# A change to a kernel

A Trainium2 kernel in Tile for eight cores. Each change is traced through the code before it is run; then its result is given, and at the end why.

## The inputs

From the reference program:

~~~python
kernel_name = 'mk_vit_tower_d1_tok_img2048_r4_e84625'
_drawn_inputs = setup_float32
def setup_float32(seed: int=0):
    np.random.seed(seed)
    _w = jnp.asarray
    def _rec_inputs():
        import jax
        import jax.numpy as jnp
        _rk = jax.random.key(0)
        x = -0.00178296 + 0.498989 * jax.random.normal(jax.random.fold_in(_rk, 1), (32, 256, 64, 2), jnp.float32)
        return x
    x = _rec_inputs()
    def _L0_tok_setup():
        import jax, jax.numpy as jnp
        import numpy as np
        H, N, CCH, LLEN = (256, 64, 1, 512)
        key = jax.random.key(0)
        k1, k2 = jax.random.split(key, 2)
        log_dt = jax.random.uniform(k1, (H,), jnp.float32, float(np.log(0.001)), float(np.log(0.1)))
        C = 0.5 * jax.random.normal(k2, (CCH, H, N, 2), jnp.float32)
        log_w_real = jnp.full((H, N), float(np.log(0.5)), jnp.float32)
        w_imag = jnp.broadcast_to(np.pi * jnp.arange(N, dtype=jnp.float32), (H, N)) + jnp.zeros((H, N), jnp.float32)
        return {'C': C, 'log_dt': log_dt, 'log_w_real': log_w_real, 'w_imag': w_imag, 'L': LLEN}
    _L0_tok_all = _L0_tok_setup()
    _L0_tok_in = {k: v for k, v in _L0_tok_all.items() if k in ('log_dt', 'log_w_real', 'w_imag')}
    del _L0_tok_all
    def _L0_attn_setup():
        import jax, jax.numpy as jnp
        import numpy as np
        key = jax.random.key(0)
        B, C, N = (8, 64, 512)
        x = jax.random.normal(key, (B, C, N), dtype=jnp.float32)
        return {'x': x}
    _L0_attn_all = _L0_attn_setup()
    _L0_attn_in = {k: v for k, v in _L0_attn_all.items() if k in ()}
    del _L0_attn_all
    def _L0_ffn_setup():
        import jax, jax.numpy as jnp
        import numpy as np
        B, S, D, E, FF, TOPK = (4, 512, 512, 8, 128, 2)
        key = jax.random.key(0)
        k0, k1, k2, k3, k4 = jax.random.split(key, 5)
        x = jax.random.normal(k0, (B, S, D), dtype=jnp.float32)
        router_w = jax.random.normal(k1, (E, D), dtype=jnp.float32) * 0.02
        w1 = jax.random.normal(k2, (E, D, FF), dtype=jnp.float32) * 0.02
        w2 = jax.random.normal(k3, (E, FF, D), dtype=jnp.float32) * 0.02
        w3 = jax.random.normal(k4, (E, D, FF), dtype=jnp.float32) * 0.02
        return {'x': x, 'router_w': router_w, 'w1': w1, 'w2': w2, 'w3': w3}
    _L0_ffn_all = _L0_ffn_setup()
    _L0_ffn_in = {k: v for k, v in _L0_ffn_all.items() if k in ('router_w', 'w1', 'w2', 'w3')}
    del _L0_ffn_all
    return {'x': x, 'L0_tok_log_dt': _L0_tok_in['log_dt'], 'L0_tok_log_w_real': _L0_tok_in['log_w_real'], 'L0_tok_w_imag': _L0_tok_in['w_imag'], 'L0_ffn_router_w': _L0_ffn_in['router_w'], 'L0_ffn_w1': _L0_ffn_in['w1'], 'L0_ffn_w2': _L0_ffn_in['w2'], 'L0_ffn_w3': _L0_ffn_in['w3']}
def setup_float32(seed=0):
    import zlib
    import numpy as np
    out = dict(_drawn_inputs(seed))
    spreads = {'L0_tok_log_w_real': (-0.6931471824645996, 0.2)}
    factors = {'L0_ffn_router_w': 3.686, 'L0_ffn_w1': 3.312, 'L0_ffn_w2': 3.242, 'L0_ffn_w3': 3.251}
    for name, (base, spread) in spreads.items():
        noise = np.random.default_rng([zlib.crc32(name.encode()), seed]).standard_normal(out[name].shape)
        drawn = base * np.exp(spread * noise) if base else spread * noise
        out[name] = jnp.asarray(drawn.astype(out[name].dtype))
    for name, factor in factors.items():
        out[name] = (out[name] * factor).astype(out[name].dtype)
    return out
def setup_inputs():
    return {k: jnp.asarray(v).astype(jnp.bfloat16) for k, v in setup_float32(0).items()}
~~~

## The kernel

This version passes the check below.

~~~python
import math
from contextlib import ExitStack
import numpy as np
import ml_dtypes
from concourse import mybir
from concourse.kernels.custom_comms.operand import get_peer_info
from concourse.libnrt import ArmIdentity
F32 = mybir.dt.float32
F16 = mybir.dt.float16
BF = mybir.dt.bfloat16
OP = mybir.AluOpType
AF = mybir.ActivationFunctionType
AX = mybir.AxisListType
G8 = [list(range(8))]
M8 = ("core_a", "core_b", "hbm")
HS = 64.0
SD = 2048.0
MAGIC = 12582912.0
TW = 2.0 * math.pi * (1 - 2e-5)
EPS = 1e-5
def input_shard_spec():
    return {
        "x": (None, M8, None, None),
        "L0_tok_log_dt": (M8,),
        "L0_tok_log_w_real": (M8, None),
        "L0_tok_w_imag": (M8, None),
    }
def _consts():
    c = np.zeros((128, 40), np.float32)
    c[:, 0:4] = (1, 128, 256, 384)
    c[:, 4:20] = np.arange(16)
    c[:, 20:28] = 16 * np.arange(8)
    off1 = np.where(np.arange(128) < 64, 0.25, 0.0)
    off2 = np.where(np.arange(128) < 64, 0.5, 0.25)
    c[:, 28] = off1
    c[:, 29] = off2
    c[:, 30] = TW * off1
    c[:, 31] = TW * off2
    c[:, 32] = TW * 0.25
    c[:, 33] = np.where(np.arange(128) < 64, 1.0, -1.0)
    c[:, 34:36] = -0.5
    return c
def _peer(arm, r):
    want = arm.logical - arm.logical % 8 + r
    for k in range(8):
        b = ArmIdentity(int(arm) - int(arm) % 8 + k, n=128)
        if b.logical == want:
            return b
    raise ValueError(r)
def kernel(tc, ins, outs):
    nc = tc.nc
    V, S, T, P = nc.vector, nc.scalar, nc.tensor, nc.gpsimd
    out = outs[0]
    x = ins["x"]
    cst_d = nc.inline_tensor(_consts(), name="cst_tab")
    idb_d = nc.inline_tensor(np.eye(128).astype(ml_dtypes.bfloat16), name="idb_tab")
    idh_d = nc.inline_tensor(np.eye(128).astype(np.float16), name="idh_tab")
    pid = nc.sync.partition_id()
    with (
        tc.sbuf_pool(name="const", bufs=1) as cp,
        tc.sbuf_pool(name="at", bufs=2) as ap,
        tc.psum_pool(name="ps", bufs=1) as pp,
        ExitStack() as stack,
    ):
        def bank(name):
            return pp.tile([128, 512], F32, name=name, tag="bank", bufs=8)
        def tp(name, dt=F16):
            return pp.tile([128, 1024], dt, name=name, tag="bank", bufs=8)
        cst = cp.tile([128, 40], F32, name="cst")
        idb = cp.tile([128, 128], BF, name="idb")
        idh = cp.tile([128, 128], F16, name="idh")
        recvg = [cp.tile([128, 8, 32, 2, 4], F16, name=f"recv{g}") for g in range(2)]
        recv = [recvg[b // 2][:, :, :, b % 2, :] for b in range(4)]
        w13 = cp.tile([128, 2, 8, 4, 128], BF, name="w13")
        w2 = cp.tile([128, 8, 512], BF, name="w2")
        rwn = cp.tile([8, 512], BF, name="rwn")
        rwT = cp.tile([128, 4, 8], F16, name="rwT")
        with tc.sbuf_pool(name="s1", bufs=1) as sp:
            ldb = sp.tile([128, 32], BF, name="ldb")
            lw2 = sp.tile([32, 2, 64], BF, name="lw2")
            wi2 = sp.tile([32, 2, 64], BF, name="wi2")
            xb = sp.tile([128, 8, 64, 2], BF, name="xb")
            dum = sp.tile([128, 2], F32, name="dum")
            V.memset(dum[:], 0.0)
            S.activation(dum[:, 0:1], dum[:, 1:2], AF.Exp)
            nc.sync.dma_start(out=lw2[:], in_=ins["L0_tok_log_w_real"][:, :].unsqueeze(1).to_broadcast([32, 2, 64]))
            nc.scalar.dma_start(out=idb[:], in_=idb_d[:, :])
            nc.sync.dma_start(out=wi2[:], in_=ins["L0_tok_w_imag"][:, :].unsqueeze(1).to_broadcast([32, 2, 64]))
            nc.scalar.dma_start(out=ldb[:], in_=ins["L0_tok_log_dt"][:].unsqueeze(0).to_broadcast([128, 32]))
            nc.sync.dma_start(out=cst[:], in_=cst_d[:, :])
            xr = x.rearrange("(s b) (q h) n r -> b q s (h n r)", b=4, q=4)
            for b in range(4):
                (nc.sync if b % 2 else nc.scalar).dma_start(
                    out=xb[32 * b : 32 * b + 32, :, :, :].rearrange("p h n r -> p (h n r)"),
                    in_=xr[b],
                )
            nc.sync.dma_start(out=idh[:], in_=idh_d[:, :])
            nc.sync.dma_start(out=rwn[:], in_=ins["L0_ffn_router_w"][:, :])
            for m, k in enumerate(("L0_ffn_w1", "L0_ffn_w3")):
                nc.sync.dma_start(
                    out=w13[:, m, :, :, :].rearrange("p e c f -> p e (c f)"),
                    in_=ins[k].rearrange("e (p c) f -> p e (c f)", c=4),
                )
            nc.sync.dma_start(out=w2[:], in_=ins["L0_ffn_w2"].rearrange("e f d -> f e d"))
            pt = tp("pt", BF)
            T.transpose(pt[:, 0:32], lw2[:].rearrange("h a n -> h (a n)"), idb[0:32, 0:32])
            T.transpose(pt[:, 32:64], wi2[:].rearrange("h a n -> h (a n)"), idb[0:32, 0:32])
            dt = sp.tile([128, 32], F32, name="dt")
            ww = sp.tile([128, 2, 32], F32, name="ww")
            wr, wi = ww[:, 0, :], ww[:, 1, :]
            S.activation(wr, pt[:, 0:32], AF.Exp)
            S.activation(dt[:], ldb[:], AF.Exp)
            V.tensor_copy(wi, pt[:, 32:64])
            ph = sp.tile([128, 32], F32, name="ph")
            tmp = sp.tile([128, 32], F32, name="tmp")
            na = sp.tile([128, 32], F32, name="na")
            ts = sp.tile([128, 2, 32, 4], F32, name="ts")
            es = sp.tile([128, 32, 4], F32, name="es")
            t = sp.tile([128, 32, 24], F32, name="t")
            ee = sp.tile([128, 32, 24], F32, name="ee")
            dn = sp.tile([128, 32], F32, name="dn")
            t2 = sp.tile([128, 32], F32, name="t2")
            kk = sp.tile([128, 32], F32, name="kk")
            lsm = cst[:, 0:4].unsqueeze(1).to_broadcast([128, 32, 4])
            lbg = cst[:, 4:28].unsqueeze(1).to_broadcast([128, 32, 24])
            V.scalar_tensor_tensor(na[:], wr, -1.0, dt[:], OP.mult, OP.mult)
            V.scalar_tensor_tensor(ph[:], wi, 1.0 / (2 * math.pi), dt[:], OP.mult, OP.mult)
            P.tensor_tensor(es[:], na[:].unsqueeze(2).to_broadcast([128, 32, 4]), lsm, OP.mult)
            P.tensor_tensor(ee[:], na[:].unsqueeze(2).to_broadcast([128, 32, 24]), lbg, OP.mult)
            V.tensor_scalar(tmp[:], ph[:], MAGIC, MAGIC, OP.add, OP.subtract)
            V.tensor_tensor(ph[:], ph[:], tmp[:], OP.subtract)
            S.activation(es[:], es[:], AF.Exp)
            last_exp = S.activation(ee[:], ee[:], AF.Exp)
            V.tensor_tensor(ts[:, 1, :, :], ph[:].unsqueeze(2).to_broadcast([128, 32, 4]), lsm, OP.mult)
            V.tensor_scalar(ts[:, 0, :, :], ts[:, 1, :, :], 0.25, None, OP.add)
            ys = sp.tile([128, 2, 32, 4], F32, name="ys")
            V.tensor_scalar(ys[:], ts[:], MAGIC, None, OP.add)
            V.scalar_tensor_tensor(ys[:], ys[:], MAGIC, ts[:], OP.subtract, OP.subtract)
            sin0 = S.activation(ys[:], ys[:], AF.Sin, scale=-TW)
            tc.add_manual_dep(
                sin0.ins, last_exp.ins.name,
                mybir.DependencyInfo(mybir.DependencyClass.NoSync, mybir.DependencyReason.DATA),
                reason="one table set at a time",
            )
            V.tensor_tensor(t[:], ph[:].unsqueeze(2).to_broadcast([128, 32, 24]), lbg, OP.mult)
            P.tensor_tensor(dn[:], wr, wr, OP.mult)
            P.tensor_tensor(t2[:], wi, wi, OP.mult)
            P.tensor_tensor(dn[:], dn[:], t2[:], OP.add)
            def trig(name, lo, hi, off, bias):
                n = hi - lo
                y = sp.tile([128, 32, n], F32, name="y_" + name)
                if off is None:
                    V.tensor_scalar(y[:], t[:, :, lo:hi], MAGIC, None, OP.add)
                else:
                    V.tensor_scalar(y[:], t[:, :, lo:hi], off, MAGIC, OP.add, OP.add)
                V.scalar_tensor_tensor(y[:], y[:], MAGIC, t[:, :, lo:hi], OP.subtract, OP.subtract)
                if bias is None:
                    i = S.activation(y[:], y[:], AF.Sin, scale=-TW)
                else:
                    i = S.activation(y[:], y[:], AF.Sin, scale=-TW, bias=bias)
                tc.add_manual_dep(
                    i.ins, sin0.ins.name,
                    mybir.DependencyInfo(mybir.DependencyClass.NoSync, mybir.DependencyReason.DATA),
                    reason="small angles first",
                )
                return y
            V.reciprocal(kk[:], dn[:])
            V.tensor_scalar(kk[:], kk[:], -2.0 * SD, None, OP.mult)
            rb = trig("rb", 0, 16, 0.25, cst[:, 32:33])
            q1 = trig("t1", 16, 24, cst[:, 28:29], cst[:, 30:31])
            rz = sp.tile([128, 2, 32, 4], F32, name="rz")
            a1 = sp.tile([128, 32], F32, name="a1")
            p1 = sp.tile([128, 2, 32], F32, name="p1")
            p2 = sp.tile([128, 2, 32], F32, name="p2")
            gg = sp.tile([128, 2, 32, 4], F32, name="gg")
            s1 = sp.tile([128, 2, 32, 3], F32, name="s1")
            s2 = sp.tile([128, 2, 32, 3], F32, name="s2")
            V.tensor_tensor(rz[:], ys[:], es[:].unsqueeze(1).to_broadcast([128, 2, 32, 4]), OP.mult)
            V.tensor_scalar(a1[:], rz[:, 0, :, 0], -1.0, None, OP.add)
            V.tensor_tensor(p1[:], ww[:], a1[:].unsqueeze(1).to_broadcast([128, 2, 32]), OP.mult)
            V.tensor_tensor(p2[:], ww[:], rz[:, 1:2, :, 0].to_broadcast([128, 2, 32]), OP.mult)
            V.tensor_tensor(p1[:, 0, :], p1[:, 0, :], p2[:, 1, :], OP.subtract)
            V.tensor_tensor(p1[:, 1, :], p1[:, 1, :], p2[:, 0, :], OP.add)
            V.tensor_tensor(gg[:, :, :, 0], p1[:], kk[:].unsqueeze(1).to_broadcast([128, 2, 32]), OP.mult)
            V.tensor_tensor(s1[:], rz[:, :, :, 1:4], gg[:, 0:1, :, 0:1].to_broadcast([128, 2, 32, 3]), OP.mult)
            V.tensor_tensor(s2[:], rz[:, :, :, 1:4], gg[:, 1:2, :, 0:1].to_broadcast([128, 2, 32, 3]), OP.mult)
            V.tensor_tensor(gg[:, 0, :, 1:4], s1[:, 0, :, :], s2[:, 1, :, :], OP.subtract)
            V.tensor_tensor(gg[:, 1, :, 1:4], s1[:, 1, :, :], s2[:, 0, :, :], OP.add)
            ca = sp.tile([128, 32, 4, 2], F16, name="ca")
            cb = sp.tile([128, 32, 4, 2], F16, name="cb")
            S.activation(ca[:], gg[:, 0, :, :].unsqueeze(3).to_broadcast([128, 32, 4, 2]), AF.Identity, scale=cst[:, 33:34])
            V.tensor_scalar(cb[:], gg[:, 1, :, :].unsqueeze(3).to_broadcast([128, 32, 4, 2]), -1.0, None, OP.mult)
            ib = trig("ib", 0, 16, None, None)
            q2 = trig("t2", 16, 24, cst[:, 29:30], cst[:, 31:32])
            rbh = sp.tile([128, 32, 16], F16, name="rbh")
            ibh = sp.tile([128, 32, 16], F16, name="ibh")
            t1d = sp.tile([128, 32, 8, 2], F16, name="t1d")
            t2d = sp.tile([128, 32, 8, 2], F16, name="t2d")
            eb, ea = ee[:, :, 0:16], ee[:, :, 16:24]
            V.tensor_tensor(rbh[:], rb[:], eb, OP.mult)
            V.tensor_tensor(
                t1d[:], q1[:].unsqueeze(3).to_broadcast([128, 32, 8, 2]), ea.unsqueeze(3).to_broadcast([128, 32, 8, 2]), OP.mult
            )
            V.tensor_tensor(ibh[:], ib[:], eb, OP.mult)
            V.tensor_tensor(
                t2d[:], q2[:].unsqueeze(3).to_broadcast([128, 32, 8, 2]), ea.unsqueeze(3).to_broadcast([128, 32, 8, 2]), OP.mult
            )
            xt = sp.tile([128, 4, 32, 8], BF, name="xt")
            xs = sp.tile([128, 4, 32, 8], BF, name="xs")
            for r, dst in ((0, xt), (1, xs)):
                px = tp("px", BF)
                for h in range(8):
                    for q in range(2):
                        T.transpose(px[64 * q : 64 * q + 64, 128 * h : 128 * h + 128], xb[:, h, :, q ^ r], idb[:])
                S.activation(
                    dst[:].rearrange("p b (q h) s -> p h b q s", q=4),
                    px[:].rearrange("p (h b q s) -> p h b q s", h=8, b=4, q=4),
                    AF.Copy,
                )
            v1 = sp.tile([128, 32, 128], F16, name="v1")
            v2 = sp.tile([128, 32, 128], F16, name="v2")
            d1 = sp.tile([128, 4, 32, 32], F16, name="d1")
            d2 = sp.tile([128, 4, 32, 32], F16, name="d2")
            def vprod(k):
                hs = slice(8 * k, 8 * k + 8)
                for dst, td, bb in ((v1, t1d, rbh), (v2, t2d, ibh)):
                    V.tensor_tensor(
                        dst[:, hs, :].rearrange("p h (a b t) -> p h a b t", a=8, t=2),
                        td[:, hs, :, :].unsqueeze(3).to_broadcast([128, 8, 8, 8, 2]),
                        bb[:, hs, :].rearrange("p h (b t) -> p h b t", t=2).unsqueeze(2).to_broadcast([128, 8, 8, 8, 2]),
                        OP.mult,
                    )
            def dprod(eng, dst, src, co, b):
                eng.tensor_tensor(
                    dst[:, b, :, :].rearrange("p h (a s t) -> p h a s t", a=4, t=2),
                    src[:, b, :, :].rearrange("p h (s t) -> p h s t", t=2).unsqueeze(2).to_broadcast([128, 32, 4, 4, 2]),
                    co[:].unsqueeze(3).to_broadcast([128, 32, 4, 4, 2]),
                    OP.mult,
                )
            for b in range(2):
                dprod(V, d1, xt, ca, b)
                dprod(V, d2, xs, cb, b)
            for b in range(2, 4):
                dprod(P, d1, xt, ca, b)
                dprod(P, d2, xs, cb, b)
            for k in range(4):
                vprod(k)
            rt = tp("rt", BF)
            for c in range(4):
                T.transpose(rt[:, c * 8 : c * 8 + 8], rwn[:].rearrange("e (p c) -> e c p", c=4)[:, c, :], idb[0:8, 0:8])
            S.activation(rwT[:].rearrange("p a b -> p (a b)"), rt[:, 0:32], AF.Copy)
            snd = [sp.tile([128, 8, 32, 2, 4], F16, name=f"snd{g}") for g in range(2)]
            with tc.collective(replica_groups=G8, shared_outs=[r[:] for r in recvg], sems=2) as cc:
                for g in range(2):
                    for k in range(4):
                        hp = bank("hp")
                        for j in range(8):
                            h = 8 * k + j
                            o = hp[:, 64 * j : 64 * j + 64]
                            for i, (vt, dd) in enumerate(((v1, d1), (v1, d2), (v2, d1), (v2, d2))):
                                T.matmul(o, vt[:, h, :], dd[:, 2 * g : 2 * g + 2, h, :], start=(i == 0), stop=(i == 3))
                        S.activation(
                            snd[g][:, :, 8 * k : 8 * k + 8, :, :].rearrange("p s h b a -> p (h b a) s"),
                            hp[:].rearrange("p (f s) -> p f s", s=8),
                            AF.Copy, scale=HS / SD,
                        )
                    n = cc.remote_dma_broadcast_einops(
                        recvg[g][:].rearrange("p r h b a -> p r (h b a)"),
                        snd[g][:].rearrange("p s h b a -> p s (h b a)"),
                        remote_sem=cc.sems[g], rearrange="R p S f -> S p R f",
                    )
                    cc.wait_inc(cc.sems[g], n, acquire=[recvg[g][:]])
        x2T = ap.tile([128, 4, 4, 256], F16, name="x2T", bufs=1)
        fp = stack.enter_context(tc.sbuf_pool(name="ff", bufs=2))
        rsd = fp.tile([128, 4, 2, 512], F16, name="rsd", bufs=1)
        me2 = ap.tile([128, 4, 2], F32, name="me2", bufs=1)
        yo = fp.tile([128, 4, 2, 512], BF, name="yo", bufs=1)
        idh2 = idh[:].unsqueeze(1).to_broadcast([128, 2, 128])
        gbs = {}
        def attention(b):
            def hT(a, c):
                return recv[b][:, 4 * c : 4 * c + 4, :, a].rearrange("p r h -> p (r h)")
            hn = tp("hn")
            for c in range(2):
                for a in range(4):
                    T.transpose(hn[:, c * 512 + a * 128 : c * 512 + a * 128 + 128], hT(a, c), idh[:])
            st = ap.tile([128, 2, 6], F32, name="st", bufs=4)
            mv = ap.tile([128, 2, 2], F32, name="mv", bufs=4)
            ve = ap.tile([128, 2], F32, name="ve", bufs=4)
            sg = ap.tile([128, 2], F32, name="sg", bufs=4)
            rs = ap.tile([128, 2], F32, name="rs", bufs=4)
            nm = ap.tile([128, 2], F32, name="nm", bufs=4)
            for c in range(2):
                V.bn_stats(st[:, c, :], hn[:, c * 512 : c * 512 + 512])
                V.bn_aggr(mv[:, c, :], st[:, c, :])
            V.tensor_scalar(ve[:], mv[:, :, 1], EPS * HS * HS, None, OP.add)
            P.tensor_tensor(rs[:], ve[:], cst[:, 34:36], OP.pow)
            V.tensor_scalar(sg[:], ve[:], 1.0 / HS, None, OP.mult)
            V.scalar_tensor_tensor(nm[:], mv[:, :, 0], -1.0, rs[:], OP.mult, OP.mult)
            nn = ap.tile([128, 2, 512], F16, name="nn", bufs=4)
            for c in range(2):
                S.activation(nn[:, c, :], hn[:, c * 512 : c * 512 + 512], AF.Identity, bias=nm[:, c : c + 1], scale=rs[:, c : c + 1])
            dgs = ap.tile([128, 2, 128], F16, name="dgs", bufs=4)
            P.tensor_tensor(dgs[:], idh2, sg[:].unsqueeze(2).to_broadcast([128, 2, 128]), OP.mult)
            yield
            pe = ap.tile([128, 4, 512], F16, name="pe", bufs=3)
            mx = ap.tile([128, 4], F32, name="mx", bufs=4)
            den = ap.tile([128, 4], F32, name="den", bufs=4)
            dgr = ap.tile([128, 4, 128], F16, name="dgr", bufs=4)
            for i in range(4):
                s = bank("s")
                for c in range(2):
                    T.matmul(s[:], nn[:, c, i * 128 : i * 128 + 128], nn[:, c, :], start=(c == 0), stop=(c == 1))
                V.tensor_reduce(mx[:, i : i + 1], s[:], AX.X, OP.max, negate=True)
                S.activation(pe[:, i, :], s[:], AF.Exp, bias=mx[:, i : i + 1], accum_out=den[:, i : i + 1])
                if i % 2:
                    sl = slice(i - 1, i + 1)
                    V.reciprocal(den[:, sl], den[:, sl])
                    P.tensor_tensor(dgr[:, sl, :], idh2, den[:, sl].unsqueeze(2).to_broadcast([128, 2, 128]), OP.mult)
            yield
            pT = ap.tile([128, 4, 512], F16, name="pT", bufs=2)
            for j in range(4):
                pt = bank("ptp")
                for i in range(4):
                    T.matmul(pt[:, i * 128 : i * 128 + 128], pe[:, i, j * 128 : j * 128 + 128], dgr[:, i, :], start=True, stop=True)
                S.activation(pT[:, j, :], pt[:], AF.Copy)
            yield
            uu = [bank("uu") for _ in range(2)]
            st2 = ap.tile([128, 2, 6], F32, name="st2", bufs=4)
            mv2 = ap.tile([128, 2, 2], F32, name="mv2", bufs=4)
            tv = ap.tile([128, 2], F32, name="tv", bufs=4)
            rr = ap.tile([128, 2], F32, name="rr", bufs=4)
            nm2 = ap.tile([128, 2], F32, name="nm2", bufs=4)
            sd2 = ap.tile([128, 2], F32, name="sd2", bufs=4)
            c2 = ap.tile([128, 2], F32, name="c2", bufs=4)
            x2 = ap.tile([128, 2, 512], F16, name="x2", bufs=3)
            for c in range(2):
                T.matmul(uu[c][:], dgs[:, c, :], nn[:, c, :], start=True, stop=False)
                for j in range(4):
                    T.matmul(uu[c][:], hT(j, c), pT[:, j, :], start=False, stop=(j == 3))
                V.bn_stats(st2[:, c, :], uu[c][:])
                V.bn_aggr(mv2[:, c, :], st2[:, c, :])
            V.scalar_tensor_tensor(tv[:], ve[:], EPS, mv2[:, :, 1], OP.mult, OP.add)
            P.tensor_tensor(rr[:], tv[:], cst[:, 34:36], OP.pow)
            V.scalar_tensor_tensor(nm2[:], mv2[:, :, 0], -1.0, rr[:], OP.mult, OP.mult)
            for c in range(2):
                S.activation(x2[:, c, :], uu[c][:], AF.Identity, bias=nm2[:, c : c + 1], scale=rr[:, c : c + 1])
            P.tensor_tensor(sd2[:], tv[:], rr[:], OP.mult)
            P.tensor_tensor(sd2[:], sd2[:], rs[:], OP.mult)
            sdx = ap.tile([128, 2], F32, name="sdx", bufs=4)
            P.tensor_copy(sdx[:], sd2[:])
            V.scalar_tensor_tensor(c2[:], mv[:, :, 0], 1.0 / HS, nm[:], OP.mult, OP.add)
            P.tensor_tensor(sd2[:], mv2[:, :, 0], rs[:], OP.mult)
            P.tensor_tensor(me2[:, b, :], sd2[:], c2[:], OP.add)
            for c in range(2):
                P.tensor_scalar(rsd[:, b, c, :], x2[:, c, :], sdx[:, c : c + 1], me2[:, b, c : c + 1], OP.mult, OP.add)
            yield
            xp = tp("xp")
            for d in range(4):
                for c in range(2):
                    T.transpose(
                        xp[:, d * 256 + c * 128 : d * 256 + c * 128 + 128],
                        x2[:, c, :].rearrange("p (l d) -> p d l", d=4)[:, d, :], idh[:],
                    )
            V.tensor_copy(x2T[:, b, :, :].rearrange("p a b -> p (a b)"), xp[:])
            yield
            gb = fp.tile([128, 8, 2, 128], F16, name="gb", bufs=3)
            gbs[b] = gb
            m8 = ap.tile([128, 2, 8], F32, name="m8", bufs=4)
            nm1 = ap.tile([128, 2], F32, name="nm1", bufs=4)
            e8 = ap.tile([128, 2, 8], F32, name="e8", bufs=4)
            g8 = ap.tile([128, 2, 8], F32, name="g8", bufs=4)
            gs = ap.tile([128, 2], F32, name="gs", bufs=4)
            g16 = ap.tile([128, 2, 8], F16, name="g16", bufs=4)
            sc8 = ap.tile([128, 2, 8], F32, name="sc8", bufs=4)
            rp = pp.tile([128, 2, 8], F32, name="rp", tag="bank", bufs=8)
            for c in range(2):
                for d in range(4):
                    T.matmul(rp[:, c, :], x2T[:, b, d, c * 128 : c * 128 + 128], rwT[:, d, :], start=(d == 0), stop=(d == 3))
            V.tensor_copy(sc8[:], rp[:])
            for c in range(2):
                V.max(m8[:, c, :], sc8[:, c, :])
            V.tensor_scalar(nm1[:], m8[:, :, 0], -1.0, None, OP.mult)
            for c in range(2):
                S.activation(e8[:, c, :], sc8[:, c, :], AF.Exp, bias=nm1[:, c : c + 1])
                V.scalar_tensor_tensor(g8[:, c, :], sc8[:, c, :], m8[:, c, 1:2], e8[:, c, :], OP.is_ge, OP.mult, accum_out=gs[:, c : c + 1])
            V.reciprocal(gs[:], gs[:])
            V.scalar_tensor_tensor(g16[:], g8[:], 0.5, gs[:].unsqueeze(2).to_broadcast([128, 2, 8]), OP.mult, OP.mult)
            yield
            gp = tp("gp")
            for c in range(2):
                T.transpose(gp[0:8, c * 128 : c * 128 + 128], g16[:, c, :], idh[:])
            gT = ap.tile([8, 256], F16, name="gT", bufs=4)
            V.tensor_copy(gT[:], gp[0:8, 0:256])
            gd = tc.dram_tile([8, 256], F16, name=f"gd{b}")
            nc.sync.dma_start(out=gd[:, :], in_=gT[:])
            nc.sync.dma_start(
                out=gb[:].rearrange("p e c t -> p (e c t)"),
                in_=gd.rearrange("e t -> (e t)").unsqueeze(0).to_broadcast([128, 2048]),
            )
            yield
        def ffn(b, c0, c1):
            gb = gbs[b]
            nt = 128 * (c1 - c0)
            tk = slice(128 * c0, 128 * c1)
            hm = fp.tile([128, 8, 256], F16, name="hm")
            for e2 in range(4):
                th = fp.tile([128, 2, 256], F32, name="th")
                u = fp.tile([128, 2, 256], F16, name="u")
                ug = fp.tile([128, 2, 256], F16, name="ug")
                es = slice(2 * e2, 2 * e2 + 2)
                xx = [bank("xx") for _ in range(2)]
                for m in range(2):
                    for k in range(2):
                        for d in range(4):
                            T.matmul(xx[m][:, k * nt : k * nt + nt], w13[:, m, 2 * e2 + k, d, :], x2T[:, b, d, tk], start=(d == 0), stop=(d == 3))
                x1 = xx[0][:, 0 : 2 * nt].rearrange("p (e t) -> p e t", e=2)
                x3 = xx[1][:, 0 : 2 * nt].rearrange("p (e t) -> p e t", e=2)
                S.activation(th[:, :, 0:nt], x1, AF.Tanh, scale=0.5)
                V.scalar_tensor_tensor(u[:, :, 0:nt], th[:, :, 0:nt], 1.0, x1, OP.add, OP.mult)
                V.tensor_tensor(ug[:, :, 0:nt], x3, u[:, :, 0:nt], OP.mult)
                P.tensor_tensor(hm[:, es, 0:nt], ug[:, :, 0:nt], gb[:, es, c0:c1, :].rearrange("p e c t -> p e (c t)"), OP.mult)
                yield
            for c in range(c0, c1):
                yy = bank("yy")
                for e in range(8):
                    T.matmul(yy[:], hm[:, e, (c - c0) * 128 : (c - c0) * 128 + 128], w2[:, e, :], start=(e == 0), stop=(e == 7))
                V.tensor_tensor(yo[:, b, c, :], yy[:], rsd[:, b, c, :], OP.add)
                yield
        o = out.rearrange("(r b) (t p) f -> p b t r f", r=8, p=128)
        def send(cc, k, b, c0, c1):
            for arm in tc.SwitchCoreId([mybir.EngineType.Pool], n=128):
                me = arm.logical % 8
                if me:
                    dst = _peer(arm, 0)
                    cc.remote_dma(
                        every[:, b, me - 1, c0:c1, :].rearrange("p c f -> p (c f)"),
                        yo[:, b, c0:c1, :].rearrange("p c f -> p (c f)"),
                        remote_sem=cc.sems[k], pid=dst.pa.pnc, routing_id=dst.pa.rid,
                        dma_engine_mask=get_peer_info(arm.pa, dst.pa).peer_dma_mask,
                    )
                else:
                    if k == 0:
                        cc.wait_entry_barrier(synchronizes=[every[:]])
                    n = sum(bin(get_peer_info(_peer(arm, r).pa, arm.pa).peer_dma_mask).count("1") for r in range(1, 8))
                    cc.wait_inc(cc.sems[k], n, acquire=[every[:, b, :, c0:c1, :]])
        def store(b, c0, c1):
            with tc.If(pid == 0):
                for c in range(c0, c1):
                    nc.sync.dma_start(out=o[:, b, c, 0, :], in_=yo[:, b, c, :])
                    nc.sync.dma_start(out=o[:, b, c, 1:8, :], in_=every[:, b, :, c, :])
        at = [attention(b) for b in range(4)]
        ff = [ffn(0, 0, 2), ffn(1, 0, 2), ffn(2, 0, 2), ffn(3, 0, 1), ffn(3, 1, 2)]
        if True:
            every = fp.tile([128, 4, 7, 2, 512], BF, name="every", bufs=1)
            with tc.collective(replica_groups=G8, shared_outs=[every[:]], sems=5) as cc:
                def run(order):
                    for w in order.split():
                        next((ff if w[0] == "f" else at)[int(w[1])], None)
                run("h0 s0 h1 h2 h3 p0 s1 u0 s2 p1 s3 x0 u1 r0 p2 p3 u2 g0 x1 u3 r1 f0 x2 f0 g1 r2 x3 f0 r3 f0 g2 f1 g3 f1 f0 f0 f1 f1")
                send(cc, 0, 0, 0, 2)
                run("f2 f2 f1 f1")
                send(cc, 1, 1, 0, 2)
                run("f2 f2 f3 f3")
                store(0, 0, 2)
                run("f2 f2")
                send(cc, 2, 2, 0, 2)
                store(1, 0, 2)
                run("f3 f3 f4 f4 f3")
                store(2, 0, 2)
                send(cc, 3, 3, 0, 1)
                run("f4 f4 f4")
                store(3, 0, 1)
                send(cc, 4, 3, 1, 2)
                store(3, 1, 2)
~~~

## The check

Each version is built for the chip and then run in the instruction-level simulator with its race detector on. The run must end, and the outputs must be finite and agree with the reference within bounds. A version can fail by a data race, a semaphore race, a deadlock, NaN or inf, wrong values, a read of memory that it has not written, or a refusal by the build. The simulator fills memory that was never written with NaN and refuses most reads of bytes that still belong to an earlier tile. Tile gives a tile its slot at its first write; tiles of one tag take their slots in the order in which the code first writes them, while other ready work may be reordered; a deadlock over slots is found when the kernel is built.

## Change 1, to the kernel above

~~~diff
--- before.py
+++ after.py
@@ -102,6 +102,12 @@
                     in_=ins[k].rearrange("e (p c) f -> p e (c f)", c=4),
                 )
             nc.sync.dma_start(out=w2[:], in_=ins["L0_ffn_w2"].rearrange("e f d -> f e d"))
+            def after(a, b, why):
+                tc.add_manual_dep(
+                    a.ins, b.ins.name,
+                    mybir.DependencyInfo(mybir.DependencyClass.NoSync, mybir.DependencyReason.DATA),
+                    reason=why,
+                )
             pt = tp("pt", BF)
             T.transpose(pt[:, 0:32], lw2[:].rearrange("h a n -> h (a n)"), idb[0:32, 0:32])
             T.transpose(pt[:, 32:64], wi2[:].rearrange("h a n -> h (a n)"), idb[0:32, 0:32])
@@ -137,15 +143,12 @@
             V.tensor_scalar(ys[:], ts[:], MAGIC, None, OP.add)
             V.scalar_tensor_tensor(ys[:], ys[:], MAGIC, ts[:], OP.subtract, OP.subtract)
             sin0 = S.activation(ys[:], ys[:], AF.Sin, scale=-TW)
-            tc.add_manual_dep(
-                sin0.ins, last_exp.ins.name,
-                mybir.DependencyInfo(mybir.DependencyClass.NoSync, mybir.DependencyReason.DATA),
-                reason="one table set at a time",
-            )
+            after(sin0, last_exp, "one table set at a time")
             V.tensor_tensor(t[:], ph[:].unsqueeze(2).to_broadcast([128, 32, 24]), lbg, OP.mult)
             P.tensor_tensor(dn[:], wr, wr, OP.mult)
             P.tensor_tensor(t2[:], wi, wi, OP.mult)
             P.tensor_tensor(dn[:], dn[:], t2[:], OP.add)
+            sins = []
             def trig(name, lo, hi, off, bias):
                 n = hi - lo
                 y = sp.tile([128, 32, n], F32, name="y_" + name)
@@ -158,11 +161,8 @@
                     i = S.activation(y[:], y[:], AF.Sin, scale=-TW)
                 else:
                     i = S.activation(y[:], y[:], AF.Sin, scale=-TW, bias=bias)
-                tc.add_manual_dep(
-                    i.ins, sin0.ins.name,
-                    mybir.DependencyInfo(mybir.DependencyClass.NoSync, mybir.DependencyReason.DATA),
-                    reason="small angles first",
-                )
+                after(i, sin0, "small angles first")
+                sins.append(i)
                 return y
             V.reciprocal(kk[:], dn[:])
             V.tensor_scalar(kk[:], kk[:], -2.0 * SD, None, OP.mult)
@@ -198,11 +198,11 @@
             t2d = sp.tile([128, 32, 8, 2], F16, name="t2d")
             eb, ea = ee[:, :, 0:16], ee[:, :, 16:24]
             V.tensor_tensor(rbh[:], rb[:], eb, OP.mult)
-            V.tensor_tensor(
+            P.tensor_tensor(
                 t1d[:], q1[:].unsqueeze(3).to_broadcast([128, 32, 8, 2]), ea.unsqueeze(3).to_broadcast([128, 32, 8, 2]), OP.mult
             )
             V.tensor_tensor(ibh[:], ib[:], eb, OP.mult)
-            V.tensor_tensor(
+            P.tensor_tensor(
                 t2d[:], q2[:].unsqueeze(3).to_broadcast([128, 32, 8, 2]), ea.unsqueeze(3).to_broadcast([128, 32, 8, 2]), OP.mult
             )
             xt = sp.tile([128, 4, 32, 8], BF, name="xt")
@@ -212,11 +212,12 @@
                 for h in range(8):
                     for q in range(2):
                         T.transpose(px[64 * q : 64 * q + 64, 128 * h : 128 * h + 128], xb[:, h, :, q ^ r], idb[:])
-                S.activation(
+                xc = S.activation(
                     dst[:].rearrange("p b (q h) s -> p h b q s", q=4),
                     px[:].rearrange("p (h b q s) -> p h b q s", h=8, b=4, q=4),
                     AF.Copy,
                 )
+                after(xc, last_exp, "exponentials first")
             v1 = sp.tile([128, 32, 128], F16, name="v1")
             v2 = sp.tile([128, 32, 128], F16, name="v2")
             d1 = sp.tile([128, 4, 32, 32], F16, name="d1")
@@ -245,6 +246,9 @@
                 dprod(P, d2, xs, cb, b)
             for k in range(4):
                 vprod(k)
+            warm = S.activation(dum[:, 0:1], dum[:, 1:2], AF.Exp)
+            for i in sins:
+                after(warm, i, "table set of the attention")
             rt = tp("rt", BF)
             for c in range(4):
                 T.transpose(rt[:, c * 8 : c * 8 + 8], rwn[:].rearrange("e (p c) -> e c p", c=4)[:, c, :], idb[0:8, 0:8])
@@ -457,7 +461,7 @@
                 def run(order):
                     for w in order.split():
                         next((ff if w[0] == "f" else at)[int(w[1])], None)
-                run("h0 s0 h1 h2 h3 p0 s1 u0 s2 p1 s3 x0 u1 r0 p2 p3 u2 g0 x1 u3 r1 f0 x2 f0 g1 r2 x3 f0 r3 f0 g2 f1 g3 f1 f0 f0 f1 f1")
+                run("h0 h1 s0 h2 h3 s1 p0 s2 u0 p1 s3 u1 x0 p2 u2 r0 p3 x1 f0 r1 u3 g0 x2 f0 g1 r2 f0 x3 f0 g2 r3 f1 f1 f0 g3 f0 f1 f1")
                 send(cc, 0, 0, 0, 2)
                 run("f2 f2 f1 f1")
                 send(cc, 1, 1, 0, 2)
~~~

### Trace

1. Hunks in diff order.
- Hunk 1 adds the helper `after(a, b, why)`, which wraps `tc.add_manual_dep` with NoSync/DATA.
- Hunk 2 replaces the edge `sin0` behind `last_exp` by a call to it, and adds the list `sins`.
- Hunk 3 does the same inside `trig` and appends each Sin to `sins`.
- Hunk 4 moves the products into `t1d` and `t2d` (each [128, 32, 8, 2], F16) from `V` to `P`.
- Hunk 5 names the two copies of `px` (a "bank" tag tile) `xc` and adds an edge behind `last_exp`.
- Hunk 6 adds `warm`, an Exp from `dum[:, 1:2]` into `dum[:, 0:1]`, behind the four Sins.
- Hunk 7 rewrites the first `run` string, the order in which the stages of `at[0..3]` and `ff[0..1]` are traced. It touches tags "bank", `pe`, `pT`, `x2`, `gb` and `hm`.

2. Helper and replaced edges. `after(sin0, last_exp, ...)` expands to the same two arguments as the removed call, `a.ins` and `b.ins.name`. `after(i, sin0, ...)` likewise. `after` is defined before its first use and nothing else has that name. These edges are unchanged.

3. `P.tensor_tensor(t1d[:], q1..., ea..., OP.mult)`. Is every operand legal for GpSimd? `q1` and `ea` are F32 tiles of pool `s1`, and `t1d` is F16 in the same pool. All are SBUF, so the rule in the Trainium skill's PSUM page that GpSimd cannot touch PSUM is not met. Each pattern has one partition dim and three free dims, with dim 0 stepping whole rows. The writers come first: `q1` by the Sin in `trig("t1", ...)`, `ea` by the Exp into `ee`, and `q2` by `trig("t2", ...)`. The readers are the four `vprod(k)` on `V`, which come later in the trace, so Tile tracks a RAW edge from `P` to `V`. The `dprod(P, ...)` calls follow on the same queue and read neither tile. Closed.

4. `after(xc, last_exp, "exponentials first")`. Can this close a cycle? `last_exp` reads `ee`, written by `P` from `na` and `cst`; `na` comes from `wr` and `dt`, which come from `pt` and `ldb`. None of these needs `px`, `xt` or `xs`. The first `px` waits for its copy, the copy waits for `last_exp`, and `last_exp` waits for nothing later. The tag "bank" has eight slots, and by then `pt` and two `px` have been written. No cycle.

5. `warm = S.activation(dum[:, 0:1], dum[:, 1:2], AF.Exp)`. Its input was written by `V.memset(dum[:], 0.0)`, and `dum` lives in `s1`, still open at this point. Its output overwrites the column of the first Exp on the same engine, and nothing reads it. The four entries of `sins` are `rb`, `t1`, `ib`, `t2`, all earlier in the trace and none depending on `warm`. The value is Exp(0), finite. Closed.

6. The stage order per batch. The yields of `attention` separate seven stages: h, s, p, u, x, r, g. The letters are only labels, and `next(...)` advances the generator named by the digit.
- New tokens for batch 0: h0 s0 p0 u0 x0 r0 g0; for 1: h1 s1 p1 u1 x1 r1 g1; for 2 and 3 the same seven.
- f0 occurs six times, which is four `e2` rounds plus two `yy` rounds. f1 occurs four times, and the next two `run` strings still supply `f1 f1` after `f2 f2`, giving six before `send(cc, 1, 1, 0, 2)`.
The counts agree with the passing string.

7. Slots under the new order.
- `pe` has 3: s0, s1, s2 take them. s3 follows p0, which holds the last reads of the first `pe`.
- `pT` has 2: p0 and p1 take them; p2 follows u0 and u1, the readers; p3 also follows u1.
- `x2` has 3: u0, u1, u2, then u3 after x0, and the `rsd` reads of batch 0 lie in u0.
- `hm` has 2: f0 and f1 hold them, and f2 starts after the sixth f0.
- "bank" has 8. `hn`, `s`, `ptp`, `uu`, `xp`, `rp`, `gp`, `xx` and `yy` each finish their reads within the stage that wrote them, so no tile stays live across a yield.
No slot cycle appears here.

8. What f0 needs at its first trip. The new string contains `... u2 r0 p3 x1 f0 r1 u3 g0 x2 f0 ...`. `ffn` begins `gb = gbs[b]`. Does the key 0 exist? In stage r, `gb = fp.tile([128, 8, 2, 128], F16, name="gb", bufs=3)` and `gbs[b] = gb` run right after the yield that ends x, so r0 sets it. No KeyError.
- `x2T[:, 0, d, tk]` is written in x0, before this f0, by `V.tensor_copy(x2T[:, b, :, :]..., xp[:])`. Those reads close.

9. Is `gb` written by then? The only writer is in stage g: `nc.sync.dma_start(out=gb[:].rearrange("p e c t -> p (e c t)"), in_=gd...to_broadcast([128, 2048]))`. Stage r computes `g16` and yields before `gp`, `gT`, `gd` and this DMA. So for batch 0 the write is traced at the token `g0`.
- The first f0 comes three tokens earlier. With e2 = 0 it runs to its first yield, and before that yield stands `P.tensor_tensor(hm[:, es, 0:nt], ug[:, :, 0:nt], gb[:, es, c0:c1, :]..., OP.mult)`, with es = 0:2 and c0:c1 = 0:2.
- That reads 512 F16 elements per partition of batch 0's `gb`, and no instruction traced earlier writes them.
In the old string the tokens ran `r0 p2 p3 u2 g0 x1 u3 r1 f0`, with g0 before f0.

10. Could Tile put the DMA ahead of the read anyway? Dependencies are taken from the access history as instructions are traced. A read traced before the write becomes a WAR edge, so the DMA of g0 is held behind this multiply. No manual edge in the diff reverses that. A tile also gets its slot at its first write, and this one has none at the read. Whatever bytes it names are unwritten or another tile's.

11. Later trips. The second f0 follows g0, so e2 = 1, 2, 3 read good values. The first f1 follows `g1`, and f2 and f3 come after g2 and g3. `gb` has 3 slots, and `g3` comes after the fourth f0, the last reader of batch 0's `gb`. Only the first f0 reads too early, in experts 0 and 1 of batch 0.

12. Weighing. The edges, the engine move and `warm` close. The certain fault, on every schedule, is the multiply in the first f0 reading `gb` of batch 0 ahead of its only writer. If the read were let through, the NaN fill would reach `hm`, then `yy` and `yo`; but the unwritten read comes first, whether it is caught at the build or in the run. The forecast is a read of memory never written.

Verdict before the run: it reads memory that it has not written, or goes out of bounds (chance of passing: 3 in 100).

### Result

The version read memory that it had not written, or went out of bounds.

~~~text
concourse.bass_interp.WorkerFailure: Worker process crashed during simulation: 1 (exit code 1), 2 (exit code 1), 3 (exit code 1), 4 (exit code 1), 5 (exit code 1), 6 (exit code 1), 7 (exit code 1), 8 (exit code 1)
Worker 1 raised RuntimeError: Attempt to read data for sbuf tensor gb_1002 (id: 141) accessed memory that's uninitialized
(The other workers' errors are in this exception's `raised`, and on stderr.)
~~~

## Trying a fix

Step 9 found this fault. Tensor gb_1002 is the tile `gb` of batch 0, and the failing read is the `hm` multiply of the first `f0`, traced before token `g0`. All eight workers crashed; worker 1's message names the tensor. The repair moves `g0` ahead of that `f0`.

~~~diff
--- before.py
+++ after.py
@@ -462,5 +462,5 @@
                     for w in order.split():
                         next((ff if w[0] == "f" else at)[int(w[1])], None)
-                run("h0 h1 s0 h2 h3 s1 p0 s2 u0 p1 s3 u1 x0 p2 u2 r0 p3 x1 f0 r1 u3 g0 x2 f0 g1 r2 f0 x3 f0 g2 r3 f1 f1 f0 g3 f0 f1 f1")
+                run("h0 h1 s0 h2 h3 s1 p0 s2 u0 p1 s3 u1 x0 p2 u2 r0 p3 x1 g0 f0 r1 u3 x2 f0 g1 r2 f0 x3 f0 g2 r3 f1 f1 f0 g3 f0 f1 f1")
                 send(cc, 0, 0, 0, 2)
                 run("f2 f2 f1 f1")
~~~

With `g0` traced before the first `f0`, the multiply depends on the DMA that fills `gb`. Every batch keeps seven attention stages, `f0` six trips and `f1` four. `g3` still follows the fourth `f0`, so the three slots of `gb` suffice, and no tile grows. The remaining risk is a fault in the new edges or the moved products that the crash hid; their operands and order look sound. Chance of passing: 90 in 100.

The patched version passed the check.

The run confirms that tracing `g0` before the first `f0` cures the unwritten read; the patched version was not run on a chip. The added edges, the moved products and `warm` passed together, and none was tested alone. The patch gives up a part of the new order: `g0` now stands ahead of `f0 r1 u3`, so the first `f0` no longer precedes the gates. By the code, moving that `f0` behind the old place of `g0` would also trace the write before the read; that order was not run.

## Why change 1 failed

A read must be traced after the write that fills its tile, because Tile builds its dependencies from the access history; `gbs[b] = gb` in stage r registers the tile and fills nothing. In the kernel that passed first, the order `r0 p2 p3 u2 g0 x1 u3 r1 f0` protected these lines.

By the code, a chip would be harmed too: gates for two experts of batch 0 would be leftover bytes, entering `yy` and the output.

The trace in hindsight. Steps 9 and 10 decided it, and both hold.

Step 6 is false in "the next two `run` strings still supply `f1 f1` after `f2 f2`": only the next one, `run("f2 f2 f1 f1")`, stands before `send(cc, 1, 1, 0, 2)`, and the one after it, `f2 f2 f3 f3`, holds no `f1`. The total of six is right, so nothing turned on it.

The engine move, the added edges and `warm` stand unchanged in the patched version, which the check accepted.

To carry over. When a change reorders stages that share tiles, through a Python dictionary or otherwise, check that the stage that writes each tile, not merely the one that creates and registers it, is traced before every stage that reads it.
